# A change to a kernel

A Trainium2 kernel in Tile. Each change is traced through the code before it is run; then its result is given, and at the end why.

## The reference

~~~python
import numpy as np
import jax
import jax.numpy as jnp
def _softmax(x, axis=-1):
    return jax.nn.softmax(x, axis=axis)
def _gelu(x):
    return jax.nn.gelu(x, approximate=True)
def _silu(x):
    return jax.nn.silu(x)
def _sigmoid(x):
    return jax.nn.sigmoid(x)
def _layernorm(x, axis=-1, eps=1e-05):
    m = jnp.mean(x, axis=axis, keepdims=True)
    v = jnp.var(x, axis=axis, keepdims=True)
    return (x - m) / jnp.sqrt(v + eps)
def _scatter_add(tgt, idx, src, axis=0):
    return tgt.at[idx].add(src)
def _segment_sum(src, seg, n):
    return jax.ops.segment_sum(src, seg, n)
kernel_name = 'mk_gnn_resnorm_d2_gnn_r16_efde8f'
def setup_inputs(seed: int=0):
    np.random.seed(seed)
    _w = jnp.asarray
    def _rec_inputs():
        import jax
        import jax.numpy as jnp
        _gk = jax.random.key(seed)
        x = -6.415e-05 + 1 * jax.random.normal(jax.random.fold_in(_gk, 1), (625, 1024), jnp.float32)
        src = jax.random.randint(jax.random.fold_in(_gk, 2), (20000,), 0, 625, jnp.int32)
        dst = jax.random.randint(jax.random.fold_in(_gk, 3), (20000,), 0, 625, jnp.int32)
        _o = jnp.argsort(dst, stable=True)
        src = src[_o]
        dst = dst[_o]
        edge_type_8 = jax.random.randint(jax.random.fold_in(_gk, 13), (20000,), 0, 8, jnp.int32)
        return (x, src, dst, edge_type_8)
    x, src, dst, edge_type_8 = _rec_inputs()
    def _L0_gnn_setup():
        import jax, jax.numpy as jnp
        import numpy as np
        NEG_SLOPE = 0.1
        EPS = 1e-05
        key = jax.random.key(seed)
        k1, k2, k3, k4, k5 = jax.random.split(key, 5)
        N, E, DIN, DOUT = (625, 10000, 1024, 1024)
        x = jax.random.normal(k1, (N, DIN), dtype=jnp.float32)
        W = jax.random.normal(k2, (DIN, DOUT), dtype=jnp.float32) * 0.02
        a = jax.random.normal(k3, (1, 2 * DOUT), dtype=jnp.float32) * 0.02
        src = jax.random.randint(k4, (E,), 0, N, dtype=jnp.int64)
        dst = jax.random.randint(k5, (E,), 0, N, dtype=jnp.int64)
        return {'x': x, 'W': W, 'a': a, 'src': src, 'dst': dst}
    _L0_gnn_all = _L0_gnn_setup()
    _L0_gnn_in = {k: v for k, v in _L0_gnn_all.items() if k in ('W', 'a')}
    del _L0_gnn_all
    def _L1_gnn_setup():
        import jax, jax.numpy as jnp
        import numpy as np
        N, D, R, E = (625, 1024, 8, 5000)
        def _rgcn(x, edge_index, edge_type, weight, root, bias):
            src, dst = (edge_index[0], edge_index[1])
            msgs = x[src]
            out = x @ root + bias
            n = x.shape[0]
            for r in range(weight.shape[0]):
                mask = (edge_type == r).astype(x.dtype)
                sums = jax.ops.segment_sum(msgs * mask[:, None], dst, num_segments=n)
                cnt = jax.ops.segment_sum(mask, dst, num_segments=n)
                mean = sums / jnp.maximum(cnt, 1.0)[:, None]
                out = out + mean @ weight[r]
            return out
        key = jax.random.key(seed)
        ks = jax.random.split(key, 8)
        s = 1.0 / np.sqrt(D)
        x = jax.random.normal(ks[0], (N, D), dtype=jnp.float32)
        edge_index = jax.random.randint(ks[1], (2, E), 0, N, dtype=jnp.int64)
        edge_type = jax.random.randint(ks[2], (E,), 0, R, dtype=jnp.int64)
        weight = jax.random.normal(ks[3], (R, D, D), dtype=jnp.float32) * s
        root = jax.random.normal(ks[4], (D, D), dtype=jnp.float32) * s
        bias = jnp.zeros((D,), dtype=jnp.float32)
        w_gate = jax.random.normal(ks[5], (2 * D, D), dtype=jnp.float32) * (1.0 / np.sqrt(2 * D))
        b_gate = jnp.zeros((D,), dtype=jnp.float32)
        return {'x': x, 'edge_index': edge_index, 'edge_type': edge_type, 'weight': weight, 'root': root, 'bias': bias, 'w_gate': w_gate, 'b_gate': b_gate}
    _L1_gnn_all = _L1_gnn_setup()
    _L1_gnn_in = {k: v for k, v in _L1_gnn_all.items() if k in ('weight', 'root', 'bias', 'w_gate', 'b_gate')}
    del _L1_gnn_all
    return {'x': x, 'src': src, 'dst': dst, 'edge_type_8': edge_type_8, 'L0_gnn_W': _L0_gnn_in['W'], 'L0_gnn_a': _L0_gnn_in['a'], 'L1_gnn_weight': _L1_gnn_in['weight'], 'L1_gnn_root': _L1_gnn_in['root'], 'L1_gnn_bias': _L1_gnn_in['bias'], 'L1_gnn_w_gate': _L1_gnn_in['w_gate'], 'L1_gnn_b_gate': _L1_gnn_in['b_gate']}
def reference(x, src, dst, edge_type_8, L0_gnn_W, L0_gnn_a, L1_gnn_weight, L1_gnn_root, L1_gnn_bias, L1_gnn_w_gate, L1_gnn_b_gate):
    import jax
    import jax.numpy as jnp
    def _L0_gnn_ref(x, W, a, src, dst):
        import jax, jax.numpy as jnp
        import numpy as np
        NEG_SLOPE = 0.1
        EPS = 1e-05
        N = x.shape[0]
        d = W.shape[1]
        h = x @ W
        a_l, a_r = (a[0, :d], a[0, d:])
        al = h @ a_l
        ar = h @ a_r
        e = jnp.exp(-jax.nn.leaky_relu(al[src] + ar[dst], negative_slope=NEG_SLOPE))
        rowsum = jax.ops.segment_sum(e, src, num_segments=N)
        h_prime = jax.ops.segment_sum(e[:, None] * h[dst], src, num_segments=N)
        h_prime = h_prime / (rowsum[:, None] + EPS)
        return jax.nn.elu(h_prime)
    def _L1_gnn_ref(x, edge_index, edge_type, weight, root, bias, w_gate, b_gate):
        import jax, jax.numpy as jnp
        import numpy as np
        N, D, R, E = (625, 1024, 8, 5000)
        def _rgcn(x, edge_index, edge_type, weight, root, bias):
            src, dst = (edge_index[0], edge_index[1])
            msgs = x[src]
            out = x @ root + bias
            n = x.shape[0]
            for r in range(weight.shape[0]):
                mask = (edge_type == r).astype(x.dtype)
                sums = jax.ops.segment_sum(msgs * mask[:, None], dst, num_segments=n)
                cnt = jax.ops.segment_sum(mask, dst, num_segments=n)
                mean = sums / jnp.maximum(cnt, 1.0)[:, None]
                out = out + mean @ weight[r]
            return out
        u = _rgcn(x, edge_index, edge_type, weight, root, bias)
        z = jnp.concatenate([u, x], axis=1) @ w_gate + b_gate
        h = jnp.tanh(u) * z + x * (1.0 - z)
        return h
    edge_index = jnp.stack([src, dst])
    x = _layernorm(x + _L0_gnn_ref(x, L0_gnn_W, L0_gnn_a, src, dst), axis=-1)
    x = _layernorm(x + _L1_gnn_ref(x, edge_index, edge_type_8, L1_gnn_weight, L1_gnn_root, L1_gnn_bias, L1_gnn_w_gate, L1_gnn_b_gate), axis=-1)
    return x
_drawn_inputs = setup_inputs
def setup_inputs(seed=0):
    import zlib
    import numpy as np
    out = dict(_drawn_inputs(seed))
    spreads = {'L1_gnn_bias': (0.0, 0.1), 'L1_gnn_b_gate': (0.0, 0.1)}
    factors = {}
    for name, (base, spread) in spreads.items():
        noise = np.random.default_rng([zlib.crc32(name.encode()), seed]).standard_normal(out[name].shape)
        drawn = base * np.exp(spread * noise) if base else spread * noise
        out[name] = jnp.asarray(drawn.astype(out[name].dtype))
    for name, factor in factors.items():
        out[name] = (out[name] * factor).astype(out[name].dtype)
    return out
~~~

## The kernel

This version passes the check below. Parts that the changes do not touch are left out, as marked.

~~~python
import math
from contextlib import ExitStack
import concourse.bass as bass
import concourse.tile as tile
from concourse import mybir
from concourse.bass import ds
from concourse.masks import make_identity
from concourse._compat import with_exitstack
F32 = mybir.dt.float32
F16 = mybir.dt.float16
BF16 = mybir.dt.bfloat16
I32 = mybir.dt.int32
I16 = mybir.dt.int16
AF = mybir.ActivationFunctionType
OP = mybir.AluOpType
AX = mybir.AxisListType
N, D, R, E = 625, 1024, 8, 20000
P = 125
NT = N // P
KC = D // 128
HALF = D // 2
# ... lines 22 to 25 left out
EPS = 1e-5
# ... lines 27 to 44 left out
):
    nc = tc.nc
    const = ctx.enter_context(tc.tile_pool(name="const", bufs=1))
# ... lines 48 to 50 left out
    small = ctx.enter_context(tc.tile_pool(name="small", bufs=4))
    ps = ctx.enter_context(tc.tile_pool(name="ps", bufs=4, space=bass.MemoryType.PSUM))
    psw = ctx.enter_context(tc.tile_pool(name="psw", bufs=2, space=bass.MemoryType.PSUM))
    def bank(name):
        return ps.tile([128, 512], F32, tag="bank", name=name)
# ... lines 56 to 82 left out
    ident = const.tile([128, 128], F32, name="ident")
    make_identity(nc, ident)
    ones = const.tile([128, 128], F32, name="ones")
# ... lines 86 to 100 left out
    before = const.tile([128, 128], BF16, name="before")
# ... lines 102 to 118 left out
    with tc.tile_pool(name="ep", bufs=1) as ep, tc.tile_pool(name="eo", bufs=4) as eo:
# ... lines 120 to 124 left out
        nc.vector.tensor_scalar(st, srcf, float(P), None, op0=OP.is_ge)
# ... lines 126 to 174 left out
        nc.vector.tensor_tensor(slot3, run, base.unsqueeze(2).to_broadcast([P, NB, EC]), op=OP.add)
# ... lines 176 to 209 left out
    al = const.tile([P, NT], F32, name="al")
    ar = const.tile([P, NT], F32, name="ar")
    with tc.tile_pool(name="scores", bufs=2) as scores:
# ... lines 213 to 220 left out
    with tc.tile_pool(name="cp", bufs=4) as cp:
# ... lines 222 to 241 left out
    def layernorm(dst_t, src_t):
# ... lines 243 to 245 left out
        mv = small.tile([P, 2], F32, name="mv")
        nc.vector.bn_aggr(mv, stats.rearrange("p g s -> p (g s)"))
        rstd = small.tile([P, 1], F32, name="rstd")
# ... lines 249 to 251 left out
    with tc.tile_pool(name="l0", bufs=1) as l0:
# ... lines 253 to 256 left out
        ar_b = l0.tile([P, NT, P], F32, name="ar_b")
        nc.scalar.copy(ar_b, p_ar[:P, :NT * 128].rearrange("p (t n) -> p t n", t=NT)[:, :, :P])
        ar_b = ar_b.rearrange("p t n -> p (t n)")
        attT = l0.tile([P, NT, N], F32, name="attT")
        rsum = l0.tile([P, NT], F32, name="rsum")
        with tc.tile_pool(name="l0a", bufs=2) as l0w:
            for t in range(NT):
                c = l0w.tile([P, N], F32, name="c")
                nc.vector.tensor_reduce(
                    c, counts[:, t * R * N:(t + 1) * R * N].rearrange("p (r n) -> p n r", r=R),
                    axis=AX.X, op=OP.add)
# ... lines 268 to 275 left out
                for g, js in enumerate(((0, 1, 2), (3, 4))):
                    p = bank(f"patt_{t}_{g}")
                    for i, j in enumerate(js):
                        nc.tensor.transpose(p[:P, i * P:(i + 1) * P], att[:, j * P:(j + 1) * P], ident[:P, :P])
# ... lines 280 to 282 left out
        nc.vector.tensor_scalar(rinv, rsum, EPS, None, op0=OP.add)
        nc.vector.reciprocal(rinv, rinv)
        with tc.tile_pool(name="l0e", bufs=2) as l0w:
            for t in range(NT):
                for half in range(2):
                    cols = slice(half * HALF, (half + 1) * HALF)
                    p = bank(f"phh_{t}_{half}")
# ... lines 290 to 292 left out
                    v = l0w.tile([P, HALF], F32, name="v")
                    nc.vector.tensor_scalar(v, p[:P, :], rinv[:, t:t + 1], None, op0=OP.mult)
                    m = l0w.tile([P, HALF], F32, name="m")
# ... lines 296 to 303 left out
    bias_row = load_row(bias, "bias_row")
    u = nodes.tile([P, NT, D], F32, tag="h", name="u")
    for half in range(2):
        cols = slice(half * HALF, (half + 1) * HALF)
        w = load_w(root, half, f"root_{half}")
        for t in range(NT):
            p = bank(f"pr_{half}_{t}")
            product(p, lambda k: x1T[:, k, :], w, t)
            nc.vector.tensor_add(u[:, t, cols], p[:P, :], bias_row[:, cols])
    l1 = ctx.enter_context(tc.tile_pool(name="l1", bufs=1))
    for r in range(R):
        cf = [l1.tile([P, N], F32, tag="cf", name=f"cf_{r}_{t}", bufs=5) for t in range(NT)]
        for t in range(NT):
            nc.scalar.copy(cf[t], count(t, r))
        p = wide(f"pn_{r}")
        for c0, c1 in BANKS:
            for t in range(NT):
                nc.tensor.matmul(p[:, c0:c1], ones[:P, :], cf[t][:, c0:c1],
                                 start=(t == 0), stop=(t == NT - 1))
        inv = l1.tile([128, N], F32, tag="inv", name=f"inv_{r}")
        nc.vector.tensor_scalar(inv, p[:, :N], 1.0, None, op0=OP.max)
        nc.vector.reciprocal(inv, inv)
        mean = []
        for k in range(KC):
            p = wide(f"pm_{r}_{k}")
            for c0, c1 in BANKS:
                for t in range(NT):
                    nc.tensor.matmul(p[:, c0:c1], x_sb[:, t, k * 128:(k + 1) * 128], cf[t][:, c0:c1],
                                     start=(t == 0), stop=(t == NT - 1))
            m = l1.tile([128, N], F32, tag="mean", name=f"mean_{r}_{k}", bufs=8)
            nc.vector.tensor_tensor(m, p[:, :N], inv, op=OP.mult)
            mean.append(m)
        for half in range(2):
            cols = slice(half * HALF, (half + 1) * HALF)
            w = load_w(weight[r], half, f"w_{r}_{half}")
            for t in range(NT):
                p = bank(f"pu_{r}_{half}_{t}")
# ... lines 341 to 344 left out
    for k in range(KC):
        p = wide(f"puT_{k}")
        for t in range(NT):
            nc.tensor.transpose(p[:, t * 128:t * 128 + P], u[:, t, k * 128:(k + 1) * 128], ident[:P, :P])
        nc.scalar.copy(uT[k].rearrange("q (t n) -> q t n", t=NT),
                       p[:, :NT * 128].rearrange("q (t n) -> q t n", t=NT)[:, :, :P])
    for half in range(2):
        cols = slice(half * HALF, (half + 1) * HALF)
        wx = load_w(w_gate[D:, :], half, f"wgx_{half}")
        wu = load_w(w_gate[:D, :], half, f"wgu_{half}")
        for t in range(NT):
            p = bank(f"pz_{half}_{t}")
            product(p, lambda k: x1T[:, k, :], wx, t, stop=False)
            product(p, lambda k: uT[k], wu, t, start=False)
            z = l1.tile([P, HALF], F32, tag="z", name=f"z_{half}_{t}", bufs=2)
# ... lines 360 to 369 left out
ST = 5
TN = N // ST
SP = ST * 128
BLOCK = 32
NBLOCK = E // BLOCK
GCOLS = 12
NG = -(-TN // GCOLS)
NGS = ST * NG
TR = ST * R
LO = 128
ONE = TN + 1
# ... lines 381 to 386 left out
EPS12 = 2.0 ** -12
# ... lines 388 to 390 left out
def windows(nd):
    def most(d):
        return E / N * d + 4.5 * math.sqrt(E / N * d)
    def least(d):
        return E / N * d - 4.5 * math.sqrt(E / N * d)
    wins = []
    for j in range(math.ceil((most(nd) + BLOCK) / 128)):
        first = max(d for d in range(nd) if d == 0 or most(d) <= 128 * j - BLOCK)
        end = min([d for d in range(1, nd) if least(d) >= 128 * (j + 1)] + [nd])
        wins.append((first, end))
    return wins
def cols_of(g):
    return min(GCOLS, TN - g * GCOLS)
# ... lines 404 to 407 left out
def rows_of(t):
    return TN
@with_exitstack
def gnn_kernel(
    ctx: ExitStack,
    tc: tile.TileContext,
    x: bass.AP,
    src: bass.AP,
    dst: bass.AP,
    etype: bass.AP,
    w0: bass.AP,
    a: bass.AP,
    weight: bass.AP,
    root: bass.AP,
    bias: bass.AP,
    w_gate: bass.AP,
    b_gate: bass.AP,
    out: bass.AP,
):
    nc = tc.nc
    top = ctx.enter_context(tc.tile_pool(name="top", bufs=1))
    astray = top.tile([1, 1], I32, name="astray")
    fast(tc, astray, x, src, dst, etype, w0, a, weight, root, bias, w_gate, b_gate, out)
    n_astray = nc.values_load(astray[0:1, 0:1], min_val=0, max_val=2 * E,
                              skip_runtime_bounds_check_because="a count of edges")
    with tc.If(n_astray > 0):
        general(tc, x, src, dst, etype, w0, a, weight, root, bias, w_gate, b_gate, out)
@with_exitstack
def fast(
    ctx: ExitStack,
    tc: tile.TileContext,
    astray: bass.AP,
    x: bass.AP,
    src: bass.AP,
    dst: bass.AP,
    etype: bass.AP,
    w0: bass.AP,
    a: bass.AP,
    weight: bass.AP,
    root: bass.AP,
    bias: bass.AP,
    w_gate: bass.AP,
    b_gate: bass.AP,
    out: bass.AP,
):
    nc = tc.nc
    const = ctx.enter_context(tc.tile_pool(name="f_const", bufs=1))
    const.tile([128, 112], F32, name="margin")
    small = ctx.enter_context(tc.tile_pool(name="f_small", bufs=4))
# ... lines 457 to 462 left out
    def bank(name, pool=None):
        if pool is None:
            pool = len(turns) % 8 // 6
            turns.append(name)
        return ps[pool].tile([128, 512], F32, tag="bank", name=name)
    def in_turn(ins):
        tc.keep_in_program_order(ins)
    def load_w0(wpool):
        chunks = []
        for k in range(KC):
            if k % 2:
                w = rawp.tile([128, 2, HALF], F32, tag="raw", name=f"w0_{k}").rearrange("p i c -> p (i c)")
# ... lines 475 to 477 left out
            chunks.append(w)
        return chunks
    def load_row(rows, ap, name):
        r = rows.tile([128, D], F32, name=name)
        nc.sync.dma_start(
            r, bass.AP(tensor=ap.tensor, offset=ap.offset, ap=[[0, 128], [1, D]])
        )
        return r
    ident = const.tile([128, 128], F32, name="ident")
    make_identity(nc, ident)
    ones = const.tile([128, 128], F32, name="ones")
    nc.vector.memset(ones, 1.0)
    half_t = const.tile([128, 1], F32, name="half_t")
    nc.vector.memset(half_t, -0.5)
    iota16 = const.tile([128, SP], F16, name="iota16")
    nc.gpsimd.iota(iota16, pattern=[[1, SP]], base=0, channel_multiplier=0,
# ... lines 494 to 497 left out
    nc.gpsimd.iota(thr.rearrange("p (t g) h -> p t g h", t=ST), pattern=[[TN, ST], [GCOLS, NG], [0, 2]], base=0,
# ... lines 499 to 506 left out
    nc.gpsimd.memset(pad, float(LO * TR * 1000))
    firsts = const.tile([128, 2, NGS, 2], F32, name="firsts")
    for b in range(2):
        for h in range(2):
            nc.gpsimd.iota(firsts[:, b, :, h].rearrange("p (t g) -> p t g", t=ST),
                           pattern=[[TR * TN, ST], [TR * GCOLS, NG]], base=TR * FIRSTS[2 * b + h],
                           channel_multiplier=0, allow_small_or_imprecise_dtypes=True)
    al = const.tile([128, ST], F32, name="al")
    ar = const.tile([128, ST], F32, name="ar")
    nc.vector.memset(al, 0.0)
    nc.vector.memset(ar, 0.0)
    rsum = const.tile([128, ST, ST], F32, name="rsum")
    src2 = const.tile([128, 2, NGS, 2, 2], F16, name="src2")
    key2 = const.tile([128, 2, NGS, 2, 2], F16, name="key2")
    passes = [(root, "root")] + [(weight[r], f"w{r}") for r in range(R)]
# ... lines 522 to 524 left out
    def fetch():
# ... lines 526 to 528 left out
        w = rawp.tile([128, 2, HALF], F32, tag="raw", name=f"raw_{name}")
        nc.sync.dma_start(w, mat[k * 128:(k + 2) * 128, h * HALF:(h + 1) * HALF].rearrange("(i p) c -> p i c", p=128))
# ... lines 531 to 535 left out
    cd = dram.tile([R, 128, ST, SP], F16, name="cd")
    packed = dram.tile([NBLOCK + 5, BLOCK], F32, name="packed")
    def tile_cols(t):
        return slice(t * TN, t * TN + rows_of(t))
# ... lines 540 to 544 left out
    def load_x(pool, t, name, bufs=None, eng=nc.sync, clear=False):
        xt = pool.tile([128, D], F32, tag="x", name=f"{name}_{t}", bufs=bufs)
        if t < ST - 1:
            eng.dma_start(xt, x[t * TN:t * TN + 128, :])
        else:
            if clear:
                nc.gpsimd.memset(xt[96:], 0.0)
            xr = x[t * TN:t * TN + rows_of(t), :]
            move_rows(rows_of(t), lambda rows: eng.dma_start(xt[rows], xr[rows]))
        return xt
    def transposed(src_t, n, name, put, pool=None):
        for g in range(2):
            p = bank(f"{name}_{g}", pool)
            for j in range(4):
                k = 4 * g + j
                nc.tensor.transpose(p[:, j * 128:j * 128 + n], src_t[:n, k * 128:(k + 1) * 128], ident[:n, :n])
            put(slice(4 * g, 4 * g + 4), p.rearrange("q (j n) -> q j n", j=4)[:, :, :n])
    banks_h = {}
    def gather_h(t, j):
        n, nj = rows_of(t), rows_of(j)
        for half in range(2):
            if j == 0:
                banks_h[t, half] = bank(f"phh_{t}_{half}", 1 if t == EARLY else 0)
            nc.tensor.matmul(banks_h[t, half][:n, :], attT[:nj, j, tile_cols(t)],
                             h_sb[:nj, j, half * HALF:(half + 1) * HALF],
                             start=(j == 0), stop=(j == ST - 1), skip_group_check=True)
    with tc.tile_pool(name="f_w", bufs=4, side="right") as wpool, \
            tc.tile_pool(name="f_hot", bufs=HOTS, side="right") as hot, \
            tc.tile_pool(name="f_xin", bufs=2) as xin, \
            tc.tile_pool(name="f_cj", bufs=2) as cjp, \
            tc.tile_pool(name="f_scores", bufs=1) as scores, \
            tc.tile_pool(name="f_att", bufs=1) as attp:
        free = attT.rearrange("p t n -> p (t n)")
        per = E // TN
        edge_rows = free[:TN, D:D + 3 * per].bitcast(I32).rearrange("p (i c) -> p i c", i=3)
        rest, pack, samples = (free[:TN, D + i * per:D + (i + 1) * per] for i in (3, 4, 5))
# ... lines 581 to 590 left out
        def x_turned(t):
            n = rows_of(t)
# ... lines 593 to 595 left out
            if t + 2 < ST:
                x_next.append(load_x(xin, t + 2, "x"))
# ... lines 598 to 600 left out
        less = scores.tile([TN, per // BLOCK, 2 * NGS], F16, name="less")
        nc.vector.tensor_tensor(
            less, samples.unsqueeze(2).to_broadcast([TN, per // BLOCK, 2 * NGS]),
            thr[:TN].rearrange("p g h -> p (g h)").unsqueeze(1).to_broadcast([TN, per // BLOCK, 2 * NGS]), op=OP.is_lt)
        nc.vector.tensor_scalar(rest, edge_rows[:, 0, :], 1.0 / TN, 0.5 / TN - 0.5, op0=OP.mult, op1=OP.add)
        nc.vector.tensor_scalar(rest, rest, MAGIC, MAGIC, op0=OP.add, op1=OP.subtract)
        nc.vector.scalar_tensor_tensor(pack, rest, float(LO * R - TN), edge_rows[:, 0, :], op0=OP.mult, op1=OP.add)
        nc.vector.scalar_tensor_tensor(pack, edge_rows[:, 1, :], float(LO * TR), pack, op0=OP.mult, op1=OP.add)
        nc.vector.scalar_tensor_tensor(pack, edge_rows[:, 2, :], float(LO), pack, op0=OP.mult, op1=OP.add)
        packed_rows = packed[1:NBLOCK + 1, :].rearrange("(p m) c -> p (m c)", p=TN)
        nc.gpsimd.dma_start(packed_rows, pack)
        xT_next = x_turned(0)
        def gather_edges():
            p = bank("p_count", 0)
            for m in range(per // BLOCK):
                nc.tensor.matmul(p[:2 * NGS, :1], less[:, m, :], ones16[:TN], start=m == 0, stop=False)
# ... lines 617 to 620 left out
            nc.vector.tensor_scalar(at_block, later[:2 * NGS], base, float(NBLOCK + 1), op0=OP.add, op1=OP.min)
            edges = scores.tile([2 * NGS, 2, 4, BLOCK], F32, name="edges")
            for b in range(2):
                nc.gpsimd.indirect_dma_start(edges[:, b].rearrange("p i c -> p (i c)"), None, packed[:, :],
                                             bass.IndirectOffsetOnAxis(ap=at_block[:, b, :1], axis=0))
            return edges
        def place_edges():
            pe = bank("p_edges", 0)[:, :4 * NGS]
            for b in range(2):
                nc.tensor.transpose(pe[:, b * 2 * NGS:(b + 1) * 2 * NGS], edges[:, b].rearrange("p i c -> p (i c)"),
                                    ident[:2 * NGS, :2 * NGS])
            q = scores.tile([128, 4 * NGS], F32, name="q")
            nc.vector.tensor_scalar(q, pe, 1.0 / LO, 0.5 / LO - 0.5, op0=OP.mult, op1=OP.add)
            nc.vector.tensor_scalar(q, q, MAGIC, MAGIC, op0=OP.add, op1=OP.subtract)
            def twice(ap):
                return ap.unsqueeze(2).to_broadcast([128, 4 * NGS, 2])
            nc.vector.tensor_tensor(key2.rearrange("p b g h w -> p (b g h) w"), twice(q),
                                    twice(firsts.rearrange("p b g h -> p (b g h)")), op=OP.subtract)
            nc.vector.scalar_tensor_tensor(src2.rearrange("p b g h w -> p (b g h) w"), twice(q), -float(LO), twice(pe),
                                           op0=OP.mult, op1=OP.add)
        ct, fours = [], []
# ... lines 642 to 644 left out
        def h_parts(t, xT):
            n = rows_of(t)
            halves_h = [bank(f"ph_{t}_{half}", 1) for half in range(2)]
            for k in range(KC):
                for half, p in enumerate(halves_h):
                    nc.tensor.matmul(p[:n, :], xT[:, k, :n], w0_sb[k][:, half * HALF:(half + 1) * HALF],
                                     start=k == 0, stop=k == KC - 1)
                if k == KC - 1:
                    for half, p in enumerate(halves_h):
                        nc.scalar.copy(h_sb[:n, t, half * HALF:(half + 1) * HALF], p[:n, :])
                yield
        def row_sums(t):
            n = rows_of(t)
            for col, row in ((al, al_row), (ar, ar_row)):
# ... lines 659 to 662 left out
        def one_hots(n):
# ... lines 664 to 666 left out
            def equal(made, v2, width):
                c = v2.shape[1]
                nc.vector.tensor_tensor(
                    made.rearrange("p c (j w) -> p c j w", w=2),
                    iota16[:, :width].rearrange("p (j w) -> p j w", w=2).unsqueeze(1).to_broadcast([128, c, width // 2, 2]),
                    v2.unsqueeze(2).to_broadcast([128, c, width // 2, 2]),
                    op=OP.is_equal)
            for b in range(-(-len(wins) // 2)):
                equal(s_hot[:, b, :i1 - i0, :, :ONE].rearrange("p g h c -> p (g h) c"),
                      src2[:, b, i0:i1].rearrange("p g h w -> p (g h) w"), ONE)
            at = 0
            for j, (first, end) in enumerate(wins):
                width = TR * (end - first)
                equal(m_hot[:, :i1 - i0, at:at + width], key2[:, j // 2, i0:i1, j % 2, :], width)
                at += width
            for i in range(i0, i1):
                built[i] = s_hot[:, :, i - i0], m_hot[:, i - i0], n
        def counts_of(i, cj):
            g = i % NG
            s_hot, m_hot, _ = built[i]
            p = bank(f"pc_{i}", 0)
            at = 0
            for j, (first, end) in enumerate(WINS[g]):
                nc.tensor.matmul(p[:, TR * first:TR * end], s_hot[:, j // 2, j % 2, :],
                                 m_hot[:, at:at + TR * (end - first)],
                                 start=j == 0, stop=j == len(WINS[g]) - 1, skip_group_check=True)
                at += TR * (WINS[0][j][1] - first)
            nd = cols_of(g)
            nc.scalar.copy(cj.rearrange("s t r d -> s (t r) d")[:, :, g * GCOLS:g * GCOLS + nd],
                           p[:, :TR * nd].rearrange("s (d q) -> s q d", q=TR))
        def all_types(j, part, put=lambda ins: None):
            n = rows_of(j)
            if part == 0:
                c4 = attp.tile([128, ST, 4, 128], F16, name="c4")[:, :, :, :n]
                fours.append(c4)
                put(nc.vector.tensor_tensor(c4, cjs[j][:, :, 0:4, :n], cjs[j][:, :, 4:8, :n], op=OP.add))
                return
            c4 = fours.pop()
            c2 = c4[:, :, 0:2, :]
            c1 = attp.tile([128, ST, 128], F16, name=f"c1_{j}")[:, :, :n]
            ct.append(c1)
# ... lines 708 to 723 stand in the diff
        def times_edges(j):
            in_turn(nc.vector.tensor_tensor(es[j], es[j], ct[j], op=OP.mult))
        def sum_scores(j):
            in_turn(nc.vector.tensor_reduce(rsum[:, :, j], es[j], axis=AX.X, op=OP.add))
        def turn_scores(j, e):
            n = rows_of(j)
            for t0, t1 in ((0, 3), (3, ST)):
                p = bank(f"patt_{j}_{t0}", 1)
                for t in range(t0, t1):
                    m = rows_of(t)
                    nc.tensor.transpose(p[:n, (t - t0) * TN:(t - t0) * TN + m], e[:m, t, :], ident[:m, :m])
                c0, c1 = t0 * TN, t1 * TN
                if j:
                    nc.scalar.copy(attT[:n, j, c0:c1], p[:n, :c1 - c0])
                else:
                    in_turn(nc.vector.tensor_copy(attT[:n, j, c0:c1], p[:n, :c1 - c0]))
        def store_counts(j, cj):
            for r in range(R):
                nc.sync.dma_start(cd[r][:, :, j * 128:(j + 1) * 128], cj[:, :, r, :])
        for k, _ in enumerate(h_parts(0, xT_next)):
# ... lines 744 to 749 left out
        es = []
# ... lines 751 to 761 left out
        n_steps = (ST - 1) * KC
        steps = 0
        def spread_ar():
            for t0, t1 in ((0, 3), (3, ST)):
                p = bank(f"p_ar_{t0}", 0)
                for t in range(t0, t1):
                    nc.tensor.transpose(p[:, (t - t0) * 128:(t - t0 + 1) * 128],
                                        ar[:, t:t + 1].to_broadcast([128, 128]), ident)
                nc.scalar.copy(ar_b[:, t0 * 128:t1 * 128], p[:, :(t1 - t0) * 128])
        def counted(j):
            if j < ST - 2:
                all_types(j, 0)
                all_types(j, 1)
# ... lines 775 to 783 stand in the diff
            scores_of(1, parts=(1,))
        for n in range(HOTS - 1):
            one_hots(n)
        for i in range(NGS):
            while steps < min(n_steps, (i + 1) * n_steps // H_GROUPS):
                next(h_steps, None)
                steps += 1
                if steps % KC == 0:
                    due.append((i + (LAG if steps < n_steps else 0), row_sums, steps // KC))
                    if steps == n_steps:
                        due.append((i + 6, first_scores, None))
            if i % NG == 0:
                cj = cjp.tile([128, ST, R, 128], F16, tag="cj", name=f"cj_{i // NG}")
                nc.gpsimd.memset(cj[:, :, :, TN:], 0.0)
                cjs.append(cj)
# ... lines 799 to 802 left out
            if i % NG == NG - 1:
                due.append((i + LAG, counted, i // NG))
# ... lines 805 to 808 left out
        for _, do, arg in due:
            do(arg)
        for _ in range(4):
            fetch()
        turn_scores(0, es[0])
        for j in range(ST):
            gather_h(0, j)
            sum_scores(j)
            if j + 1 < ST:
                later_types = j + 3 if j < 2 else None
                if later_types:
                    all_types(later_types, 0, in_turn)
                times_edges(j + 1)
                if later_types:
                    all_types(later_types, 1, in_turn)
                if j + 2 < ST:
                    scores_of(j + 2)
                turn_scores(j + 1, es[j + 1])
            for t in range(1, EARLY):
                gather_h(t, j)
    rinv = const.tile([128, ST], F32, name="rinv")
    nc.vector.tensor_reduce(rinv, rsum, axis=AX.X, op=OP.add)
    nc.vector.tensor_scalar(rinv, rinv, EPS, None, op0=OP.add)
    nc.vector.reciprocal(rinv, rinv)
    rneg = const.tile([128, ST], F32, name="rneg")
    nc.vector.tensor_scalar(rneg, rinv, -1.0, None, op0=OP.mult)
    def rstd_of(stats, n):
# ... lines 836 to 842 stand in the diff
    xp = ctx.enter_context(tc.tile_pool(name="f_x1", bufs=1, side="right"))
    def prepare(count, pinned=False):
        for _ in range(count):
            if not fetched:
                return
            w, i, name = fetched.pop(0)
            g, m, e = (up.tile([128, HALF], F32R, tag=tag, name=f"{tag}_{name}_{i}") for tag in ("g", "m", "e"))
            w = w[:, i, :]
            nc.scalar.activation(g, w, AF.Copy, scale=DOWN)
            nc.scalar.activation(e, w, AF.Copy, scale=UP12 * DOWN)
            rest = nc.vector.scalar_tensor_tensor(m, w, UP12, e.bitcast(F32), op0=OP.mult, op1=OP.subtract)
            if pinned:
                in_turn(rest)
            nc.vector.tensor_tensor(e, g.bitcast(F32), m.bitcast(F32), op=OP.subtract)
            ready.append((g, m, e))
# ... lines 858 to 860 left out
    def pieces_of(h, l, d, ks, p):
        nc.scalar.activation(h[:, ks, :], p, AF.Copy, scale=DOWN)
        nc.vector.tensor_tensor(l[:, ks, :], p, h[:, ks, :].bitcast(F32), op=OP.subtract)
# ... lines 864 to 868 left out
    def dense_tiles(ts, chunks, name, by_chunk):
        sums = {t: (bank(f"p1_{name}_{t}"), bank(f"p2_{name}_{t}")) for t in ts}
        def first(t, k, g, m):
            h, l, _ = x1[t]
            nc.tensor.matmul(sums[t][0], h[:, k, :], g, start=k == 0, stop=False, skip_group_check=True)
            nc.tensor.matmul(sums[t][0], l[:, k, :], m, start=False, stop=k == KC - 1, skip_group_check=True)
        def second(t, k, e):
            nc.tensor.matmul(sums[t][1], x1[t][2][:, k, :], e, start=k == 0, stop=k == KC - 1, skip_group_check=True)
        for k, (g, m, e) in enumerate(chunks):
            for t in ts:
                first(t, k, g, m)
                if by_chunk:
                    second(t, k, e)
        if not by_chunk:
            for k, (g, m, e) in enumerate(chunks):
# ... lines 884 to 895 stand in the diff
                if after:
                    after(t)
        prepare(2 * KC - UNITS)
    x1d = dram.tile([N, D], F32, name="x1d")
    elus = ExitStack()
    elu = elus.enter_context(tc.tile_pool(name="f_elu", bufs=2, side="right"))
    def attend(t):
        n = rows_of(t)
        x_t = load_x(elu, t, "x1", bufs=ST, clear=True)
        for half in range(2):
            cols = slice(half * HALF, (half + 1) * HALF)
            p = banks_h.pop((t, half))
            m = elu.tile([128, HALF], F32, name="m")
            q = elu.tile([128, HALF], F32, name="q")
            nc.scalar.activation(m[:n], p[:n, :], AF.Relu, scale=rneg[:n, t:t + 1])
            nc.scalar.activation(m[:n], m[:n], AF.Exp, scale=-1.0)
# ... lines 912 to 923 stand in the diff
    def start_rows(pool, row, tags):
        made = []
        for t in range(ST):
            parts = [pool.tile([128, HALF], F32, tag=tags[h] + f"_{t}", name=f"{row.name}_{tags[h]}_{t}") for h in range(2)]
            for h, part in enumerate(parts):
                nc.sync.dma_start(part, bass.AP(tensor=row.tensor, offset=row.offset + h * HALF, ap=[[0, 128], [1, HALF]]))
            made.append(parts)
        return made
    prepare(KC, pinned=True)
    for j in range(ST):
        gather_h(EARLY, j)
    done = [attend(0)]
    turned_pieces(done[0], 0, "x1")
    for j in range(ST):
# ... lines 938 to 944 stand in the diff
            turned_pieces(done[1], 1, "x1")
    def add_to(acc, h):
        def put(t, p1, p2):
            at = acc[t][h][:rows_of(t)]
# ... lines 949 to 960 stand in the diff
    aggp = agg.enter_context(tc.tile_pool(name="f_agg", bufs=1, side="right"))
# ... lines 962 to 983 stand in the diff
        nc.sync.dma_start(c, cd[r])
        cs.append(c)
    def cast_counts(r):
        c16 = cs.pop(0)
        c = aggp.tile([128, ST, SP], F32R, tag="cf", name=f"cf_{r}")
        for t in range(ST):
            nc.scalar.copy(c[:, t, :], c16[:, t, :])
# ... lines 991 to 999 stand in the diff
            def put(t, p1, p2):
                n = rows_of(t)
                v = l1p.tile([128, HALF], F32, tag="v", name="v", bufs=2)
                nc.scalar.activation(v[:n], p1, AF.Copy, scale=1.0 + EPS12)
                nc.vector.scalar_tensor_tensor(v[:n], p2, -EPS12, v[:n], op0=OP.mult, op1=OP.add)
                hi, lo = (yp.tile([128, HALF], F32R, tag=f"y{i}_{t}", name=f"y{i}_{t}") for i in range(2))
                nc.scalar.copy(hi[:n], v[:n])
# ... lines 1007 to 1012 stand in the diff
                n = rows_of(j)
                if t0 == 0:
                    banks_u[j] = bank(f"pu_{r}_{h}_{j}")
                p = banks_u[j]
                for t in range(t0, t1):
                    m = rows_of(t)
                    for i, piece in enumerate(y[t]):
                        nc.tensor.matmul(p, c[:m, t, j * 128:(j + 1) * 128], piece[:m], start=(t == 0 and i == 0),
                                         stop=(t == ST - 1 and i == 1), skip_group_check=True)
# ... lines 1022 to 1027 stand in the diff
                part(j, ST - 1, ST)
            for j in range(2, ST):
                part(j, 0, ST)
        cf.pop(0)
        if r + 1 < R:
            cast_counts(r + 1)
    agg.close()
    z = start_rows(yp, b_gate, ("y0", "y1"))
    gp = ctx.enter_context(tc.tile_pool(name="f_gate", bufs=1))
    stats = gp.tile([128, ST, 2, 6], F32, name="stats_z")
    def turn_u(t):
        n = rows_of(t)
        h, l, d = x1[t] = [xp.tile([128, KC, 128], F32R, tag=f"{i}_{t}", name=f"u_{i}_{t}") for i in "hld"]
        for half in range(2):
            p = bank(f"pu_{t}_{half}")
            for j in range(4):
                nc.tensor.transpose(p[:, j * 128:(j + 1) * 128], u[t][half][:, j * 128:(j + 1) * 128], ident)
# ... lines 1045 to 1048 left out
    def x1_rows(t, h):
        n = rows_of(t)
        v = gp.tile([128, HALF], F32, tag="xr", name=f"xr_{t}_{h}", bufs=4)
        move_rows(n, lambda rows: nc.sync.dma_start(v[rows], x1d[t * TN + rows.start:t * TN + rows.stop,
                                                                 h * HALF:(h + 1) * HALF]))
        return v
    def mix(h):
        def put(t, p1, p2):
            n = rows_of(t)
            xr = x1_rows(t, h)
            th = u[t][h][:n]
            nc.gpsimd.tensor_tensor(th, th, xr[:n], op=OP.subtract)
            at = z[t][h][:n]
            if (t, h) == (ST - 1, 1):
                nc.vector.scalar_tensor_tensor(at, p1, 1.0 + EPS12, at, op0=OP.mult, op1=OP.add)
                nc.vector.tensor_tensor(at, at, th, op=OP.mult)
                nc.vector.scalar_tensor_tensor(at, xr[:n], 2.0, at, op0=OP.mult, op1=OP.add)
                nc.scalar.activation(th, th, AF.Copy, scale=-EPS12)
                nc.vector.tensor_tensor(th, p2, th, op=OP.mult)
                nc.vector.tensor_tensor(at, at, th, op=OP.add)
            else:
                add_to(z, h)(t, p1, p2)
                nc.vector.tensor_tensor(at, at, th, op=OP.mult)
                nc.vector.scalar_tensor_tensor(at, xr[:n], 2.0, at, op0=OP.mult, op1=OP.add)
            nc.vector.bn_stats(stats[:n, t, h, :], at)
            if h == 1:
                mv, rstd = rstd_of(stats[:, t], n)
                if t < ST - 1:
                    shift = small.tile([128, 1], F32, name="shift")
                    nc.gpsimd.tensor_tensor(shift[:n], mv[:n, 0:1], rstd[:n], op=OP.mult)
                    nc.gpsimd.tensor_scalar(shift[:n], shift[:n], -1.0, None, op0=OP.mult)
                for half in range(2):
                    at = z[t][half][:n]
                    if t < ST - 1:
                        nc.scalar.activation(at, at, AF.Identity, scale=rstd[:n], bias=shift[:n])
                    else:
                        nc.vector.tensor_scalar(at, at, mv[:n, 0:1], rstd[:n], op0=OP.subtract, op1=OP.mult)
                    rows_out = out[t * TN:t * TN + n, half * HALF:(half + 1) * HALF]
                    move_rows(n, lambda rows: nc.sync.dma_start(rows_out[rows], at[rows]))
        return put
    dense("wgx0", add_to(z, 0), goes_on=True)
    dense("wgx1", add_to(z, 1), after=lambda t: t < ST - 2 and turn_u(t), goes_on=True)
    dense("wgu0", mix(0), after=lambda t: t < 2 and turn_u(t + ST - 2), goes_on=True)
    dense("wgu1", mix(1))
# ... lines 1093 to 1095 left out
def kernel(**inputs):
# ... lines 1097 to 1103 left out
    for name in _INS:
        a = _np.ascontiguousarray(inputs[name])
        arrays[f"in_{name}_dram"] = a
        args.append(nc.dram_tensor(f"in_{name}_dram", a.shape, _mybir.dt.from_np(a.dtype), kind="ExternalInput").ap())
    for i, (shape, dtype) in enumerate(_OUTS):
        dt = _mybir.dt.from_np(_np.dtype(dtype))
        args.append(nc.dram_tensor(f"out_{i}_dram", shape, dt, kind="ExternalOutput").ap())
# ... lines 1111 to 1115 left out
~~~

## The check

Each version is built for the chip and then run in the instruction-level simulator with its race detector on. The run must end, and the outputs must be finite and agree with the reference within bounds. A version can fail by a data race, a semaphore race, a deadlock, NaN or inf, wrong values, a read of memory that it has not written, or a refusal by the build. The simulator fills memory that was never written with NaN and refuses most reads of bytes that still belong to an earlier tile. Tile gives a tile its slot at its first write; tiles of one tag take their slots in the order in which the code first writes them, while other ready work may be reordered; a deadlock over slots is found when the kernel is built.

## Change 1, to the kernel above

~~~diff
--- before.py
+++ after.py
@@ -708,16 +708,15 @@
             put(nc.vector.tensor_tensor(c2, c2, c4[:, :, 2:4, :], op=OP.add))
             put(nc.vector.tensor_tensor(c1, c2[:, :, 0, :], c2[:, :, 1, :], op=OP.add))
         ar_b = attp.tile([128, SP], F32, name="ar_b")
-        def sums_of(j, eng):
+        def scores_of(j, parts=(0, 1)):
             n = rows_of(j)
-            e = attp.tile([128, ST, 128], F32, name=f"e_{j}")[:, :, :n]
-            i = eng.tensor_tensor(e, ar_b[:, j * 128:j * 128 + n].unsqueeze(1).to_broadcast([128, ST, n]),
-                                  al.unsqueeze(2).to_broadcast([128, ST, n]), op=OP.add)
-            es.append(e)
-            return i
-        def scores_of(j, parts=(0, 1)):
             if 0 in parts:
-                in_turn(nc.vector.scalar_tensor_tensor(es[j], ct[j], 1.0, es[j], op0=OP.min, op1=OP.mult))
+                e = attp.tile([128, ST, 128], F32, name=f"e_{j}")[:, :, :n]
+                es.append(e)
+                in_turn(nc.vector.tensor_tensor(
+                    e, ar_b[:, j * 128:j * 128 + n].unsqueeze(1).to_broadcast([128, ST, n]),
+                    al.unsqueeze(2).to_broadcast([128, ST, n]), op=OP.add))
+                in_turn(nc.vector.scalar_tensor_tensor(e, ct[j], 1.0, e, op0=OP.min, op1=OP.mult))
             if 1 in parts:
                 in_turn(nc.vector.scalar_tensor_tensor(es[j], es[j], SLOPE, es[j], op0=OP.mult, op1=OP.max))
                 nc.scalar.activation(es[j], es[j], AF.Exp, scale=-1.0)
@@ -775,9 +774,6 @@
             store_counts(j, cjs[j])
         def first_scores(_):
             spread_ar()
-            in_turn(sums_of(0, nc.vector))
-            for j in range(1, ST):
-                sums_of(j, nc.gpsimd)
             scores_of(0)
             scores_of(1, parts=(0,))
             times_edges(0)
@@ -836,7 +832,7 @@
         mv = small.tile([128, 2], F32, name="mv")
         nc.vector.bn_aggr(mv[:n], stats[:n].rearrange("p g s -> p (g s)"))
         rstd = small.tile([128, 1], F32, name="rstd")
-        nc.gpsimd.tensor_scalar(rstd[:n], mv[:n, 1:2], EPS, None, op0=OP.add)
+        nc.vector.tensor_scalar(rstd[:n], mv[:n, 1:2], EPS, None, op0=OP.add)
         nc.gpsimd.tensor_tensor(rstd[:n], rstd[:n], half_t[:n], op=OP.pow)
         return mv, rstd
     up = ctx.enter_context(tc.tile_pool(name="f_units", bufs=UNITS, side="right"))
@@ -884,12 +880,12 @@
                 for t in ts:
                     second(t, k, e)
         return sums
-    def dense(name, put, after=None, goes_on=False):
+    def dense(name, put, after=None, goes_on=False, whole=False):
         chunks = [ready.pop(0) for _ in range(KC)]
         steps = [(t,) for t in range(ST - 2)] + ([(ST - 2, ST - 1)] if goes_on else [(ST - 2,), (ST - 1,)])
         for ts in steps:
             for t, (p1, p2) in dense_tiles(ts, chunks, name, ts[0] == 0 or len(ts) > 1).items():
-                n = rows_of(t)
+                n = 128 if whole else rows_of(t)
                 put(t, p1[:n, :], p2[:n, :])
                 if t == 1:
                     prepare(UNITS - KC)
@@ -912,12 +908,15 @@
             nc.scalar.activation(q[:n], p[:n, :], AF.Relu, scale=rinv[:n, t:t + 1])
             v = x_t[:n, cols]
             nc.vector.scalar_tensor_tensor(v, m[:n], -1.0, v, op0=OP.add, op1=OP.add)
-            (nc.gpsimd if t else nc.vector).tensor_tensor(v, q[:n], v, op=OP.add)
+            nc.vector.tensor_tensor(v, q[:n], v, op=OP.add)
         stats = small.tile([128, 2, 6], F32, name="stats")
         for g in range(2):
             nc.vector.bn_stats(stats[:n, g, :], x_t[:n, g * HALF:(g + 1) * HALF])
         mv, rstd = rstd_of(stats, n)
-        nc.vector.tensor_scalar(x_t[:n], x_t[:n], mv[:n, 0:1], rstd[:n], op0=OP.subtract, op1=OP.mult)
+        shift = small.tile([128, 1], F32, name="shift")
+        nc.vector.tensor_scalar(shift[:n], mv[:n, 0:1], -1.0, None, op0=OP.mult)
+        nc.scalar.activation(shift[:n], shift[:n], AF.Copy, scale=rstd[:n])
+        nc.scalar.activation(x_t[:n], x_t[:n], AF.Identity, scale=rstd[:n], bias=shift[:n])
         rows_out = x1d[t * TN:t * TN + n, :]
         move_rows(n, lambda rows: nc.sync.dma_start(rows_out[rows], x_t[rows]))
         return x_t
@@ -938,7 +937,7 @@
         gather_h(EARLY + 1, j)
     stage.close()
     l1p = ctx.enter_context(tc.tile_pool(name="f_l1", bufs=1))
-    u = start_rows(l1p, bias, ("u0", "u1"))
+    u = [[l1p.tile([128, HALF], F32, tag=f"u{h}_{t}", name=f"u{h}_{t}") for h in range(2)] for t in range(ST)]
     for t in (1, 2):
         done.append(attend(t))
         if t == 1:
@@ -949,12 +948,18 @@
             nc.vector.scalar_tensor_tensor(at, p1, 1.0 + EPS12, at, op0=OP.mult, op1=OP.add)
             nc.vector.scalar_tensor_tensor(at, p2, -EPS12, at, op0=OP.mult, op1=OP.add)
         return put
+    def start_u(h):
+        def put(t, p1, p2):
+            at = u[t][h]
+            nc.scalar.activation(at, p1, AF.Copy, scale=1.0 + EPS12)
+            nc.vector.scalar_tensor_tensor(at, p2, -EPS12, at, op0=OP.mult, op1=OP.add)
+        return put
     def later_x1(t):
         if t + 2 < ST:
             if t + 3 < ST:
                 done.append(attend(t + 3))
             turned_pieces(done[t + 2], t + 2, "x1")
-    dense("root0", add_to(u, 0), after=later_x1, goes_on=True)
+    dense("root0", start_u(0), after=later_x1, goes_on=True, whole=True)
     elus.close()
     yp = ctx.enter_context(tc.tile_pool(name="f_y", bufs=1))
     agg = ExitStack()
@@ -962,22 +967,26 @@
     inv = yp.tile([128, ST, R], F32, name="inv")
     nc.vector.memset(inv, 1.0)
     ins16 = aggp.tile([128, ST, SP], F16, tag="cs", name="ins16")[:R]
-    ins = aggp.tile([128, ST, SP], F32, tag="cf", name="ins")[:R, 0, :]
     nc.sync.dma_start(ins16, cd[:, ONE, :, :])
-    nc.gpsimd.tensor_tensor(ins, ins16[:, 0, :], ins16[:, 1, :], op=OP.add)
-    for t in range(2, ST):
-        nc.gpsimd.tensor_tensor(ins, ins16[:, t, :], ins, op=OP.add)
-    p = bank("p_ins")
-    for t in range(ST):
-        n = rows_of(t)
-        nc.tensor.transpose(p[:n, t * R:(t + 1) * R], ins[:, t * 128:t * 128 + n], ident[:R, :R])
-        nc.vector.tensor_scalar(inv[:n, t, :], p[:n, t * R:(t + 1) * R], 1.0, None, op0=OP.max)
-    nc.vector.reciprocal(inv, inv)
-    in_r = small.tile([R, 1], F32, name="in_r")
-    nc.vector.tensor_reduce(in_r, ins, axis=AX.X, op=OP.add)
-    p = bank("p_all")
-    nc.tensor.matmul(p[:1, :1], in_r, ones[:R, :1], start=True, stop=True)
-    nc.vector.tensor_scalar(astray, p[:1, :1], -1.0, float(E), op0=OP.mult, op1=OP.add)
+    ins = iota16[:R]
+    ident16 = src2.rearrange("p b g h w -> p (b g h w)")[:R, :R]
+    def add_ins():
+        nc.vector.tensor_copy(ident16, ident[:R, :R])
+        nc.vector.tensor_tensor(ins, ins16[:, 0, :], ins16[:, 1, :], op=OP.add)
+        for t in range(2, ST):
+            nc.vector.tensor_tensor(ins, ins16[:, t, :], ins, op=OP.add)
+    def use_ins():
+        p = bank("p_ins")
+        for t in range(ST):
+            nc.tensor.matmul(p[:TN, t * R:(t + 1) * R], ins[:, t * 128:t * 128 + TN], ident16, start=True, stop=True)
+        p = p[:TN, :ST * R]
+        nc.vector.tensor_scalar(inv[:TN].rearrange("p t r -> p (t r)"), p, 1.0, None, op0=OP.max)
+        nc.vector.reciprocal(inv, inv)
+        in_p = small.tile([TN, 1], F32, name="in_p")
+        nc.vector.tensor_reduce(in_p, p, axis=AX.X, op=OP.add)
+        p = bank("p_all")
+        nc.tensor.matmul(p[:1, :1], in_p, ones[:TN, :1], start=True, stop=True)
+        nc.vector.tensor_scalar(astray, p[:1, :1], -1.0, float(E), op0=OP.mult, op1=OP.add)
     cs, cf = [], []
     def load_counts(r):
         c = aggp.tile([128, ST, SP], F16, tag="cs", name=f"cs_{r}")
@@ -991,9 +1000,10 @@
         cf.append(c)
         if r + 1 < R:
             load_counts(r + 1)
+    dense("root1", start_u(1), goes_on=True, whole=True)
+    add_ins()
     load_counts(0)
     cast_counts(0)
-    dense("root1", add_to(u, 1), goes_on=True)
     for r in range(R):
         for h in range(2):
             y = {}
@@ -1007,6 +1017,8 @@
                 nc.vector.tensor_tensor(lo[:n], v[:n], hi[:n].bitcast(F32), op=OP.subtract)
                 y[t] = hi, lo
             dense(f"w{r}_{h}", put)
+            if (r, h) == (0, 0):
+                use_ins()
             c = cf[0]
             banks_u = {}
             def part(j, t0, t1):
@@ -1022,6 +1034,12 @@
                 if t1 == ST:
                     at = u[j][h][:n]
                     nc.vector.scalar_tensor_tensor(at, p[:n], inv[:n, j, r:r + 1], at, op0=OP.mult, op1=OP.add)
+                    if r == 1:
+                        nc.vector.tensor_tensor(at, at, bias_row[:n], op=OP.add)
+            if r == 1:
+                bias_row = l1p.tile([128, HALF], F32, tag="v", name=f"bias_{h}", bufs=2)
+                nc.sync.dma_start(bias_row, bass.AP(tensor=bias.tensor, offset=bias.offset + h * HALF,
+                                                    ap=[[0, 128], [1, HALF]]))
             for j in range(2):
                 part(j, 0, ST - 1)
             for j in range(2):
~~~

### Trace

1. The hunks, in order.
   - `sums_of` is folded into `scores_of`, so `e_{j}` is made on VectorE at use and `es` grows later. `first_scores` loses its sums.
   - `rstd_of` moves the EPS add to VectorE.
   - `dense` gains `whole`, which makes `n` 128.
   - `attend` drops a GpSimd add and normalises on ScalarE through a new `shift` tile in `small`.
   - `u` is no longer filled with bias rows. `start_u` writes it from the root product.
   - In-degree counts move to `add_ins` and `use_ins`, in F16, on the bytes of `iota16` and `src2`. Tag "cf" loses `ins`, and `p_ins` and `p_all` move.
   - `dense("root1")` moves before `load_counts(0)`.
   - `bias_row` takes tag "v" in `l1p` and is added at r == 1.

2. Does `es[j]` exist at each use? `first_scores` calls `scores_of(0)` and `scores_of(1, parts=(0,))`, giving es[0] and es[1]. Then `times_edges(0)` and `scores_of(1, parts=(1,))` use those. In the last loop, j=0 runs `times_edges(1)` and then `scores_of(2)`, appending es[2]. j=1 uses es[2] and appends es[3], j=2 appends es[4], and j=3 uses es[4]. Indices match append order.

3. Is `ct[j]` ready? `counted` makes ct[0..2] because of `j < ST - 2`. j=0 makes ct[3] with `later_types` 3, before `scores_of(3)` at j=1. j=1 makes ct[4], read at j=2. `ar_b` is written by `spread_ar()` before `scores_of(0)`, and `al` was memset over all 128 rows. The `in_turn` chain follows program order, and each link depends only on earlier writes, so it forms no cycle. Each `e_{j}` keeps its own name in `attp`.

4. `rstd_of`: VectorE writes `rstd[:n]`, GpSimd raises it to the power. Both operands are SBUF, and Tile orders the two engines.

5. `attend`: `shift` = -mean by VectorE, then ScalarE Copy with `scale=rstd[:n]`, then Identity with scale and bias. This gives rstd*x - mean*rstd, equal to the former (x-mean)*rstd. Is a [P,1] scale legal with Copy? The Trainium skill's ScalarE page says scale may be a per-partition pointer operand; it singles out Copy only for some operand handling without detail. The only pointer here is the scale, and bias is left at its default. Some doubt remains about the builder, with no rule against it. `shift` shares shape [128, 1] with the later tile of that name in `mix`; four slots suffice, because each is released after the Identity.

6. `start_u` with `whole=True` reads 128 rows of `p1` and `p2`. Are rows 125..127 written? The matmuls take `h[:, k, :]`, 128 columns, so all 128 output partitions are written. Are those columns finite? `load_x` brings 128 rows for t<4 (t=3 covers rows 375..502), and for t=4 `clear=True` memsets `xt[96:]`. `attend` changes only `[:n]`. The body of `turned_pieces` is left out, but `pieces_of` writes `h[:, ks, :]` across all columns, and the same matmuls already read them all. So rows 125..127 of `u` are finite. They are needed, since `turn_u` transposes all of `u[t][half]`, formerly covered by the bias broadcast.

7. Values in `u`: ScalarE writes p1*(1+EPS12), then VectorE adds -EPS12*p2, matching `add_to` with a zero start. Both halves are covered, `start_u(0)` by root0 and `start_u(1)` by root1. Relation updates touch `at = u[j][h][:n]` only after both. The two sums sit in separate banks, so the ScalarE and VectorE reads do not share one.

8. Bias: at r == 1, `bias_row` is bound before the `part` calls of that h, and `part` reads it as a closure. The add sits under `t1 == ST`, which each j meets once per h. So bias goes in once for every (j, h). Rows 125..127 miss it, but they are not output rows.

9. Can tag "v" with bufs=2 block? Before `bias_row` come five `v` tiles of `dense(f"w1_{h}")`. `bias_row` waits for the fourth, which is released after its `lo`. The next dense takes the fifth's slot, and its second `v` waits for the five bias adds. Those need only earlier work, such as matmuls, `y` pieces and the load of `bias_row`. PSUM banks for these parts come earlier in the turn too. No cycle appears.

10. `ins16` holds tag "cs" until `add_ins` has read it. `add_ins()` stands before `load_counts(0)`, so the one slot is free when the next `cs` tile is first written. "cf" is now used only by `cast_counts`.

11. `ins = iota16[:R]` is [8, 640] F16, equal to `ins16[:, 0, :]`. Later readers of `iota16` or `src2` in `fast`? Their printed users are `one_hots` and `place_edges`, long before; Tile orders the overwrite after those reads. Per-type in-degrees average 4, exact in F16. `ident16` is [8, 8], written before use from the F32 `ident`, and 2*55*2*2 = 440 elements hold it.

12. `use_ins`: lhsT [8,125] and rhs [8,8], both F16, give [125,8] at columns t*8. Each start clears the bank's written bits but not data, and no group accumulates, so earlier columns stand. All 40 columns on 125 rows are written. `inv[:TN]` is 125 by 40, matching. The max and the sum read one PSUM input each. `in_p` [125,1] against `ones[:TN, :1]` gives the total edge count, so `astray` is E minus it, as before.

13. Order of `inv`: `use_ins()` runs before the first `part` at (0,0), whose update reads `inv`. `p_ins` and `p_all` shift the turn of banks. Any eight consecutive turns cover six slots of one pool and two of the other, and `goes_on` holds four, so no wait turns on itself.

14. Every followed question closed. The riskiest new access is the 128-row read in `start_u`, closed by the full-width `h[:, k, :]` matmul and `clear=True`. Remaining doubt lies in Copy with a pointer scale and in slot waits through unseen lines. The forecast is a pass.

Verdict before the run: it passes the check (chance of passing: 86 in 100).

### Result

The version passed the check.

## Why change 1 passed

A near version produced NaN or inf:

~~~text
NonfiniteError: pu_0_0_6799 has 1536 nan elements, 2.34375%
~~~

From that version to this one:

~~~diff
--- before.py
+++ after.py
@@ -881,10 +881,10 @@
                     second(t, k, e)
         return sums
-    def dense(name, put, after=None, goes_on=False):
+    def dense(name, put, after=None, goes_on=False, whole=False):
         chunks = [ready.pop(0) for _ in range(KC)]
         steps = [(t,) for t in range(ST - 2)] + ([(ST - 2, ST - 1)] if goes_on else [(ST - 2,), (ST - 1,)])
         for ts in steps:
             for t, (p1, p2) in dense_tiles(ts, chunks, name, ts[0] == 0 or len(ts) > 1).items():
-                n = rows_of(t)
+                n = 128 if whole else rows_of(t)
                 put(t, p1[:n, :], p2[:n, :])
                 if t == 1:
@@ -951,5 +951,5 @@
     def start_u(h):
         def put(t, p1, p2):
-            at = u[t][h][:rows_of(t)]
+            at = u[t][h]
             nc.scalar.activation(at, p1, AF.Copy, scale=1.0 + EPS12)
             nc.vector.scalar_tensor_tensor(at, p2, -EPS12, at, op0=OP.mult, op1=OP.add)
@@ -960,5 +960,5 @@
                 done.append(attend(t + 3))
             turned_pieces(done[t + 2], t + 2, "x1")
-    dense("root0", start_u(0), after=later_x1, goes_on=True)
+    dense("root0", start_u(0), after=later_x1, goes_on=True, whole=True)
     elus.close()
     yp = ctx.enter_context(tc.tile_pool(name="f_y", bufs=1))
@@ -1001,5 +1001,5 @@
         if r + 1 < R:
             load_counts(r + 1)
-    dense("root1", start_u(1), goes_on=True)
+    dense("root1", start_u(1), goes_on=True, whole=True)
     add_ins()
     load_counts(0)
~~~

The likeliest break is in rows 125..127 of each `u` tile. The old `start_rows(l1p, bias, ("u0", "u1"))` filled all 128 rows with a broadcast DMA. The change removes that, and the relation updates touch only `[:n]`, 125 rows. Yet `turn_u` transposes `u[t][half][:, j * 128:(j + 1) * 128]` with the full `ident`, so all 128 rows are read.

Two lines keep it right: `n = 128 if whole else rows_of(t)` and `at = u[t][h]`, with `whole=True` on both root products. The product rows are written because `h[:, k, :]` is 128 columns wide. Those columns come, through `turned_pieces`, whose body is left out, from the tile of `load_x`, which reads 128 rows of x for t < 4 and, for t = 4, clears `xt[96:]`.

The near version wrote only `u[t][h][:rows_of(t)]`. Its message names `pu_0_0` with 1536 NaN. Three unwritten rows become 3 columns in each of 4 blocks on 128 partitions: 3 × 4 × 128 = 1536, which is 2.34375% of 128 × 512. That points to `turn_u(0)`, half 0.

The deciding rule is the checker's: never-written memory holds NaN, and the transpose reads it. The count comes from the message.

On a chip. No chip run of this version is shown, and a pass in the simulator leaves that open.

The trace in hindsight. Step 6 decided it: it asked whether rows 125..127 of `u` are written and finite, and noted that `turn_u` needs them now that the bias broadcast is gone. The near version's 1536 NaN are those rows.

Step 5's doubt over Copy with a [P, 1] scale is settled for the build and simulator. Step 14's doubt over slot waits is settled for the build.

Step 6 rested partly on `turned_pieces`, whose body is left out. Step 13 rested on left-out pool sizes ("six slots of one pool and two of the other"); the printed turn rule only chooses the pool. No second fault was named.

To carry over. When a change replaces a full-tile fill by a computed first write, check that the write covers every row a later full-width transpose reads, padding rows included, and that the source of those rows is finite.
